# A change to a kernel

A Trainium2 kernel in Tile for eight cores. Each change is traced through the code before it is run; then its result is given, and at the end why.

## The inputs

From the reference program:

~~~python
kernel_name = 'mk_cond_resid_d1_seqx_r2_4806c4'
_drawn_inputs = setup_float32
def setup_float32(seed: int=0):
    np.random.seed(seed)
    _w = jnp.asarray
    def _rec_inputs():
        import jax
        import jax.numpy as jnp
        _rk = jax.random.key(0)
        x = 0.000341 + 1 * jax.random.normal(jax.random.fold_in(_rk, 1), (4, 1024, 512), jnp.float32)
        _lenS = 1024 - jax.random.randint(jax.random.fold_in(_rk, 7), (4,), 0, max(1, 1024 // 4) + 1, jnp.int32)
        _lenS2 = 1024 - jax.random.randint(jax.random.fold_in(_rk, 8), (4,), 0, max(1, 1024 // 4) + 1, jnp.int32)
        cond_512 = -0.003599 + 1.01223 * jax.random.normal(jax.random.fold_in(_rk, 11), (4, 256), jnp.float32)
        return (x, cond_512)
    x, cond_512 = _rec_inputs()
    def _L0_cond_setup():
        import jax, jax.numpy as jnp
        import numpy as np
        B, L, D = (8, 1024, 512)
        key = jax.random.key(0)
        k0, k1, k2, k3 = jax.random.split(key, 4)
        hidden0 = jax.random.normal(k0, (B, D // 2), dtype=jnp.float32)
        hidden1 = jax.random.normal(k1, (B, D // 2), dtype=jnp.float32)
        x = jax.random.normal(k2, (B, L, D), dtype=jnp.float32)
        W = jax.random.normal(k3, (3 * D, D), dtype=jnp.float32) * (1.0 / np.sqrt(3 * D))
        b = jnp.zeros((D,), dtype=jnp.float32)
        return {'hidden0': hidden0, 'hidden1': hidden1, 'x': x, 'W': W, 'b': b}
    _L0_cond_all = _L0_cond_setup()
    _L0_cond_in = {k: v for k, v in _L0_cond_all.items() if k in ('W', 'b')}
    del _L0_cond_all
    return {'x': x, 'cond_512': cond_512, 'L0_cond_W': _L0_cond_in['W'], 'L0_cond_b': _L0_cond_in['b']}
def setup_float32(seed=0):
    import zlib
    import numpy as np
    out = dict(_drawn_inputs(seed))
    spreads = {'L0_cond_b': (0.0, 0.1)}
    factors = {}
    for name, (base, spread) in spreads.items():
        noise = np.random.default_rng([zlib.crc32(name.encode()), seed]).standard_normal(out[name].shape)
        drawn = base * np.exp(spread * noise) if base else spread * noise
        out[name] = jnp.asarray(drawn.astype(out[name].dtype))
    for name, factor in factors.items():
        out[name] = (out[name] * factor).astype(out[name].dtype)
    return out
def setup_inputs():
    return {k: jnp.asarray(v).astype(jnp.bfloat16) for k, v in setup_float32(0).items()}
~~~

## The kernel

This version passes the check below.

~~~python
from concourse import bass, mybir
from concourse.libnrt import (
    PhysicalAddress,
    get_dma_mask_from_physical,
    logical_to_physical_core_id,
)
from concourse.masks import make_identity
BF = mybir.dt.bfloat16
F32 = mybir.dt.float32
ALU = mybir.AluOpType
AX = mybir.AxisListType
ET = mybir.EngineType
NB, L, D = 4, 1024, 512
H = D // 2
P = 128
R = 64
RC = 8
XG = [[0], [1], [2], [3]]
POOL_STORES = {(0, 0): (0, [0], 1), (1, 1): (1, [0], None)}
BYJ = [True, True, False, False]
JGROUPS = [[0], [1], [2, 3], [4, 5], [6, 7]]
TGROUPS = [[0], [1], [2, 3], [4, 5], [6, 7]]
PAIRS = [[0, 1], [4, 5], [2, 3], [6, 7]]
def input_shard_spec():
    return {
        "x": (None, ("core_a", "core_b"), None),
        "cond_512": (None, ("core_a", "core_b")),
        "L0_cond_W": (None, "hbm"),
        "L0_cond_b": ("hbm",),
    }
def _phys(arm, rank):
    return logical_to_physical_core_id(arm.logical - arm.logical % 8 + rank, arm.node_id_4)
def _mask(src, dst):
    return get_dma_mask_from_physical(src, dst)
def _popcount(m):
    return bin(m).count("1")
def kernel(tc, ins, outs):
    nc = tc.nc
    x, cond, W, b = ins["x"], ins["cond_512"], ins["L0_cond_W"], ins["L0_cond_b"]
    out = outs[0]
    nx = len(XG)
    slot_of = {}
    k = nx + 2
    for t in range(NB):
        for j in range(2) if BYJ[t] else [None]:
            for grp in JGROUPS if BYJ[t] else TGROUPS:
                if grp != [0]:
                    for r in grp:
                        slot_of[t, j, r] = k
                    k += 1
    nsems = k
    with (
        tc.tile_pool(name="const", bufs=1) as const,
        tc.tile_pool(name="work", bufs=1) as work,
        tc.tile_pool(name="psT", bufs=3, space=bass.MemoryType.PSUM) as psT,
        tc.tile_pool(name="psM", bufs=3, space=bass.MemoryType.PSUM) as psM,
        tc.tile_pool(name="psS", bufs=1, space=bass.MemoryType.PSUM) as psS,
        tc.manual_schedule(engines={ET.PE, ET.SP, ET.DVE, ET.Activation, ET.Pool}),
    ):
        xt = [const.tile([P, 2, D], BF, name=f"x{t}") for t in range(NB)]
        w2 = const.tile([P, 4, H], BF, name="w2")
        w1 = const.tile([P, 4, H], BF, name="w1")
        w3 = const.tile([P, H], BF, name="w3")
        c4 = const.tile([NB, 2, 64], BF, name="c4")
        cT = const.tile([P, NB], BF, name="cT")
        bcol = const.tile([P, 2], BF, name="bcol")
        ones = const.tile([P, RC], BF, name="ones")
        junk = const.tile([P, 512], BF, name="junk")
        ident_t = const.tile([P, P], BF, name="ident")
        ident = ident_t[:]
        F = [4 * len(gr) for gr in XG] + [2 * NB]
        PB = [const.tile([P, 4, 2, F[i]], BF if i < nx else F32, name=f"pb{i}") for i in range(nx + 1)]
        pay = [const.tile([P, F[i]], BF if i < nx else F32, name=f"pay{i}") for i in range(nx + 1)]
        O = [[const.tile([P, 2, 2, H], BF, name=f"o{t}_{g}") for g in range(4)] for t in range(NB)]
        def load_x(eng, t):
            eng.dma_start(out=xt[t][:], in_=x[t].rearrange("(p j) k -> p j k", j=2))
        nc.vector.memset(junk[:], 0.0)
        nc.vector.memset(ident, 0.0)
        nc.vector.memset(ones[:], 1.0 / L)
        def warm(n, k=512):
            for w in range(n):
                wps = psM.tile([P, 512], F32, name="ps")
                nc.tensor.matmul(wps[:, 0:k], lhsT=junk[:, 0:P], rhs=junk[:, 0:k], start=True, stop=True)
        def colsum_part(cs, i, js):
            (t,) = XG[i]
            for c in range(4):
                for j in js:
                    nc.tensor.matmul(cs[:, c, :], lhsT=xt[t][:, j, c::4], rhs=ones[:], start=(j == js[0]), stop=(j == js[-1]))
        cs0 = psS.tile([P, 4, RC], F32, name="cs")
        x0 = x[0].rearrange("(p j) k -> p j k", j=2)
        w1v = W[0:D, :].rearrange("(p c) n -> p c n", c=4)
        for arm in tc.SwitchCoreId([ET.SP, ET.PE, ET.Pool], n=128):
            h, g = arm.logical % 2, (arm.logical % 8) // 2
            nc.sync.dma_start(out=xt[0][:, h, :], in_=x0[:, h, :])
            nc.sync.dma_start(out=xt[0][:, 1 - h, :], in_=x0[:, 1 - h, :])
            nc.gpsimd.dma_start(out=w3[:], in_=W[2 * D : 3 * D, :].rearrange("(k g q) n -> g k q n", k=2, g=4)[g])
            nc.sync.dma_start(out=c4[:], in_=cond[:, :].unsqueeze(1).to_broadcast([NB, 2, 64]))
            nc.sync.dma_start(out=w2[:], in_=W[D : 2 * D, :].rearrange("(p c) n -> p c n", c=4))
            nc.sync.dma_start(out=bcol[:], in_=b[:].rearrange("(o p) -> p o", o=2), allow_slow_non_contiguous=True)
            nc.sync.dma_start(out=w1[:, 0:2, :], in_=w1v[:, 0:2, :])
            nc.sync.dma_start(out=w1[:, 2:4, :], in_=w1v[:, 2:4, :])
            warm(4)
            warm(1, 128)
            colsum_part(cs0, 0, [h])
        with tc.collective(
            replica_groups=[list(range(8))],
            shared_outs=[p[:] for p in PB] + [o[:, :, 1, :] if g == 0 else o[:] for oo in O for g, o in enumerate(oo)],
            sems=nsems,
        ) as cc:
            LS = cc.sems[nx + 1]
            make_identity(nc, ident, nomemset=True)
            pid_v = nc.vector.partition_id()
            hv = pid_v % 2
            hcol = hv * H
            xTs, pss, pbTs, pbSs, bTs, mts, late, css = {}, {}, {}, {}, {}, {}, {}, {}
            pcs = const.tile([P, 2, NB], F32, name="pcs")
            def colsum(i):
                if i == 0:
                    css[i] = cs0
                    return
                css[i] = psS.tile([P, 4, RC], F32, name="cs")
                colsum_part(css[i], i, [0] if i == 1 else [0, 1])
            def gate():
                nc.vector.memset(xt[1][0:1, 0, 0:1], 0.0)
                for arm in tc.SwitchCoreId([ET.SP], n=128):
                    for s in range(2):
                        j = s ^ (arm.logical % 2)
                        nc.sync.dma_start(out=xt[1][:, s, :], in_=x[1].rearrange("(p j) k -> p j k", j=2)[:, j, :])
                load_x(nc.sync, 2)
            def load_last():
                for arm in tc.SwitchCoreId([ET.SP], n=128):
                    if arm.logical % 8:
                        nc.sync.keepalive_nop([nc.sync.lower_ap(mts[0][:, 1, :])])
                    load_x(nc.sync, 3)
            def condT():
                tp = psT.tile([P, 4, P], BF, name="tp")
                nc.tensor.transpose(tp[:, 0, 0:NB], c4[:].rearrange("b o k -> b (o k)"), ident[0:NB, 0:NB])
                nc.scalar.copy(cT[:], tp[:, 0, 0:NB])
            def condpart():
                cs = psS.tile([P, 4, RC], F32, name="cs")[:, 0, 0 : 2 * NB]
                for oh in range(2):
                    o = cs[:, NB * oh : NB * (oh + 1)]
                    nc.tensor.matmul(o, lhsT=w3[:, oh * P : (oh + 1) * P], rhs=cT[:], start=True, stop=True)
                css[nx] = cs
            def payload(i):
                src = css[i] if i == nx else css[i][:, :, 0]
                if i in (1, 2, 3, nx):
                    nc.scalar.copy(pay[i][:], src)
                else:
                    nc.vector.tensor_copy(pay[i][:], src)
            def bcast(i):
                inc = cc.remote_dma_broadcast_einops(
                    PB[i][:].rearrange("p g h f -> p (g h) f"), pay[i][:], remote_sem=cc.sems[i], repeat="R p f -> S p R f", local_sem=LS
                )
                cc.wait_inc(cc.sems[i], inc, acquire=[PB[i][:]])
            def reduce_cond():
                nc.vector.tensor_reduce(
                    pcs[:].rearrange("p a b -> p (a b)"),
                    PB[nx][:, :, bass.ds(hv, 1), :].rearrange("p g h f -> p (h f) g"),
                    axis=AX.X,
                    op=ALU.add,
                )
            def bias_mm(i):
                gr = XG[i]
                n = len(gr)
                assert n == 1
                m = 8 if i < 2 else 4
                pbT = psS.tile([P, 2, m, R // m], F32, name="pbT")
                for oh in range(2):
                    for c in range(4):
                        part = PB[i][:, :, :, c].rearrange("p g h -> p (g h)") if i < 2 else PB[i][:, :, 0, c]
                        part = part.unsqueeze(2).to_broadcast([P, m, R // m])
                        nc.tensor.matmul(pbT[:, oh, :, :], lhsT=w2[:, c, oh * P : (oh + 1) * P], rhs=part, start=(c == 0), stop=False)
                    nc.tensor.matmul(pbT[:, oh, 0, 0:1], lhsT=ident, rhs=bcol[:, oh : oh + 1], start=False, stop=True)
                pbTs[i] = pbT
            def bias_red(i):
                pbT = pbTs[i]
                if i == 0:
                    reduce_cond()
                pbSs[i] = work.tile([P, 2], F32, name=f"pbS{i}")
                nc.vector.tensor_reduce(pbSs[i][:], pbT[:, :, :, 0], axis=AX.X, op=ALU.add)
            def bias_add(i):
                gr = XG[i]
                n = len(gr)
                pbS = pbSs[i]
                bT = work.tile([P, 2, n], BF, name=f"bT{i}")
                nc.vector.tensor_tensor(bT[:], pbS[:].unsqueeze(2), pcs[:, :, gr[0] : gr[0] + n], op=ALU.add)
                bTs[i] = bT
            def bias(i):
                bias_mm(i)
                bias_red(i)
                bias_add(i)
            def transp(t, j, cs=(0, 1, 2, 3)):
                if j == 0 and cs[0] == 0:
                    xTs[t] = work.tile([P, 4, 2, P], BF, name=f"xT{t}")
                tp = psT.tile([P, 4, P], BF, name="tp") if cs[0] == 0 else late[t, j]
                for c in cs:
                    nc.tensor.transpose(tp[:, c, :], xt[t][:, j, c::4], ident)
                late[t, j] = tp
            def unload(t, j):
                if (j == 0) != (t == 1):
                    nc.vector.tensor_copy(xTs[t][:, :, j, :], late[t, j][:])
                else:
                    nc.scalar.copy(xTs[t][:, :, j, :], late[t, j][:])
            def main(t, j, cs=(0, 1, 2, 3)):
                if (t, j) not in pss:
                    pss[t, j] = psM.tile([P, 512], F32, name="ps")
                ps = pss[t, j]
                for c in cs:
                    nc.tensor.matmul(ps[:, 0:H], lhsT=xTs[t][:, c, j, :], rhs=w1[:, c, :], start=(c == 0), stop=False)
            def finish(t, j):
                i = [k for k, gr in enumerate(XG) if t in gr][0]
                q = XG[i].index(t)
                if j == 0:
                    mts[t] = O[t][0][:, :, 0, :]
                ps = pss[t, j]
                for oh in range(2):
                    nc.tensor.matmul(
                        ps[:, oh * P : (oh + 1) * P], lhsT=bTs[i][:, oh, q : q + 1].to_broadcast([P, P]), rhs=ident, start=False, stop=(oh == 1)
                    )
            def emit(t, j):
                ps = pss[t, j]
                nc.vector.scalar_tensor_tensor(mts[t][:, j, :], ps[:, 0:H], 0.0, xt[t][:, j, bass.ds(hcol, H)], op0=ALU.max, op1=ALU.add)
            def store(arm, eng, t, grp, j):
                me = arm.pa.phys
                js = slice(0, 2) if j is None else slice(j, j + 1)
                g = grp[0] // 2
                if grp != [0]:
                    src = grp if grp[0] else grp[1:]
                    tot = sum(_popcount(_mask(_phys(arm, s), me)) for s in src)
                    h = slice(src[0] % 2, 2)
                    for jj in (0, 1) if j is None and BYJ[t] else (j,):
                        ja = js if jj is None or t == 1 else slice(jj, jj + 1)
                        cc.wait_inc(cc.sems[slot_of[t, jj, src[0]]], tot, acquire=[O[t][g][:, ja, h, :]])
                rows = out[t, g * 256 : (g + 1) * 256, :].rearrange("(p j) n -> p j n", j=2)[:, js, :]
                if grp == [0]:
                    eng.dma_start(out=rows[:, :, 0:H], in_=mts[t][:, js, :])
                elif len(grp) == 1:
                    h = grp[0] % 2
                    eng.dma_start(out=rows[:, :, h * H : (h + 1) * H], in_=O[t][g][:, js, h, :])
                else:
                    eng.dma_start(out=rows, in_=O[t][g][:, js].rearrange("p j h n -> p j (h n)"))
            def ship(t, part=None):
                js = slice(0, 2) if part is None else slice(part, part + 1)
                for arm in tc.SwitchCoreId([ET.Pool], n=128):
                    r = arm.logical % 8
                    if r == 0:
                        if (t, part) in POOL_STORES:
                            store(arm, nc.gpsimd, *POOL_STORES[t, part])
                        continue
                    flip = r % 2 if t == 1 else 0
                    dst = _phys(arm, 0)
                    pa = PhysicalAddress.from_phys(dst)
                    cc.remote_dma_fused(
                        [
                            bass.RemoteDMATransfer(
                                dma_engine_mask=_mask(arm.pa.phys, dst),
                                pieces=[
                                    (
                                        [bass.Src(mts[t][:, jj, :])],
                                        [bass.Dst(O[t][r // 2][:, jj ^ flip, r % 2, :], rid=pa.rid, pnc=pa.pnc, write_sem=cc.sems[slot_of[t, part, r]].sem)],
                                    )
                                    for jj in range(js.start, js.stop)
                                ],
                            )
                        ],
                        local_sem=LS,
                    )
            def pool_store(*a):
                for arm in tc.SwitchCoreId([ET.Pool], n=128):
                    if arm.logical % 8 == 0:
                        store(arm, nc.gpsimd, *a)
            def stores():
                order = [(0, [0], 0), (0, [1], 0), (0, [4, 5], 0), (0, [2, 3], 0)]
                order += [(0, [4, 5], 1), (0, [2, 3], 1), (0, [6, 7], None)]
                order += [(1, [1], None)] + [(1, grp, None) for grp in PAIRS[1:]]
                for t in range(2, NB):
                    order += [(t, grp, None) for grp in PAIRS]
                for arm in tc.SwitchCoreId([ET.Pool, ET.SP], n=128):
                    r = arm.logical % 8
                    me = arm.pa.phys
                    sent = (nx + 1) * nc.gpsimd.remote_dma_broadcast_local_sem_inc
                    if r == 0:
                        for k, (t, grp, j) in enumerate(order):
                            store(arm, nc.sync, t, grp, j)
                    else:
                        sent += sum(2 if bj else 1 for bj in BYJ) * _popcount(_mask(me, _phys(arm, 0)))
                    cc.wait_inc(LS, sent, acquire_for_writing=[p[:] for p in pay] + ([mts[u] for u in range(NB)] if r else []), block_collective=True)
            colsum(0)
            payload(0)
            gate()
            bcast(0)
            warm(1, 320)
            condT()
            transp(0, 0, (0, 1, 2))
            condpart()
            payload(nx)
            bcast(nx)
            transp(0, 0, (3,))
            unload(0, 0)
            transp(0, 1)
            unload(0, 1)
            bias_mm(0)
            main(0, 0, (0, 1))
            bias_red(0)
            bias_add(0)
            main(0, 0, (2, 3))
            finish(0, 0)
            emit(0, 0)
            colsum(1)
            payload(1)
            main(0, 1)
            finish(0, 1)
            emit(0, 1)
            load_last()
            bcast(1)
            ship(0, 0)
            ship(0, 1)
            transp(1, 0)
            unload(1, 0)
            transp(1, 1)
            unload(1, 1)
            bias_mm(1)
            colsum(2)
            payload(2)
            bcast(2)
            pool_store(0, [1], 1)
            bias_red(1)
            main(1, 0)
            bias_add(1)
            finish(1, 0)
            emit(1, 0)
            ship(1, 0)
            main(1, 1)
            finish(1, 1)
            emit(1, 1)
            ship(1, 1)
            transp(2, 0)
            unload(2, 0)
            transp(2, 1)
            unload(2, 1)
            bias_mm(2)
            bias_red(2)
            bias_add(2)
            main(2, 0)
            finish(2, 0)
            emit(2, 0)
            colsum(3)
            payload(3)
            bcast(3)
            main(2, 1)
            finish(2, 1)
            emit(2, 1)
            ship(2)
            transp(3, 0)
            unload(3, 0)
            transp(3, 1)
            unload(3, 1)
            bias(3)
            main(3, 0)
            finish(3, 0)
            emit(3, 0)
            main(3, 1)
            finish(3, 1)
            emit(3, 1)
            ship(3)
            stores()
            seen = [p[:] for p in PB] + [o[:] for oo in O for o in oo]
            nc.sync.keepalive_nop([nc.sync.lower_ap(ap) for ap in seen])
            nc.sync.clobber_nop([nc.sync.lower_ap(p[:]) for p in pay])
~~~

## The check

Each version is built for the chip and then run in the instruction-level simulator with its race detector on. The run must end, and the outputs must be finite and agree with the reference within bounds. A version can fail by a data race, a semaphore race, a deadlock, NaN or inf, wrong values, a read of memory that it has not written, or a refusal by the build. The simulator fills memory that was never written with NaN and refuses most reads of bytes that still belong to an earlier tile. Tile gives a tile its slot at its first write; tiles of one tag take their slots in the order in which the code first writes them, while other ready work may be reordered; a deadlock over slots is found when the kernel is built.

## Change 1, to the kernel above

~~~diff
--- before.py
+++ after.py
@@ -231,7 +231,7 @@
                     h = slice(src[0] % 2, 2)
                     for jj in (0, 1) if j is None and BYJ[t] else (j,):
                         ja = js if jj is None or t == 1 else slice(jj, jj + 1)
-                        cc.wait_inc(cc.sems[slot_of[t, jj, src[0]]], tot, acquire=[O[t][g][:, ja, h, :]])
+                        cc.wait_inc(cc.sems[slot_of[t, jj if BYJ[t] else None, src[0]]], tot, acquire=[O[t][g][:, ja, h, :]])
                 rows = out[t, g * 256 : (g + 1) * 256, :].rearrange("(p j) n -> p j n", j=2)[:, js, :]
                 if grp == [0]:
                     eng.dma_start(out=rows[:, :, 0:H], in_=mts[t][:, js, :])
@@ -274,8 +274,8 @@
                 order = [(0, [0], 0), (0, [1], 0), (0, [4, 5], 0), (0, [2, 3], 0)]
                 order += [(0, [4, 5], 1), (0, [2, 3], 1), (0, [6, 7], None)]
                 order += [(1, [1], None)] + [(1, grp, None) for grp in PAIRS[1:]]
-                for t in range(2, NB):
-                    order += [(t, grp, None) for grp in PAIRS]
+                order += [(2, [0, 1], 0), (2, [0, 1], 1)] + [(2, grp, None) for grp in PAIRS[1:]]
+                order += [(3, [0, 1], 0), (3, [0, 1], 1)] + [(3, grp, None) for grp in PAIRS[1:]]
                 for arm in tc.SwitchCoreId([ET.Pool, ET.SP], n=128):
                     r = arm.logical % 8
                     me = arm.pa.phys
~~~

### Trace

1. Hunk one: in `store`, the semaphore index changes from `slot_of[t, jj, src[0]]` to `slot_of[t, jj if BYJ[t] else None, src[0]]`; the count `tot` and the acquired slice stay. Hunk two: in `order`, for t = 2 and t = 3, the single `(t, [0, 1], None)` becomes `(t, [0, 1], 0)` and `(t, [0, 1], 1)`, while `PAIRS[1:]` follow as before. Touched: `O[2][0]`, `O[3][0]`, the semaphores for rank 1 at those t, and output rows 0 to 255 of both. No tile, tag, PSUM bank or pool changes.

2. Is the new key always present? `slot_of` is filled with j in 0, 1 for `BYJ[t]` true (t = 0, 1) and with None for t = 2, 3. For t = 0 or 1 the expression yields `jj`, which is 0 or 1 there, so nothing changes. For t = 2, `[0, 1]`, j = 0, the loop `for jj in (0, 1) if j is None and BYJ[t] else (j,)` gives one trip with jj = 0; the key becomes `(2, None, 1)`, which exists because `TGROUPS` holds `[1]`. The old expression would have raised a KeyError there. The lookup closes.

3. Are the DMA operands legal? For j = 0, `js = slice(0, 1)`, `src = [1]`, `h = slice(1, 2)` and `ja = slice(0, 1)`, so `O[2][0][:, 0:1, 1:2, :]` is acquired. The transfer reads `O[2][0][:, 0:1]` as [128, 1, 512] and writes `rows` of shape [128, 1, 512]. Shapes agree, j = 0 and j = 1 cover disjoint output rows, and both start on 128 partitions. Bounds close.

4. Who writes those bytes? The h = 0 half is `mts[t] = O[t][0][:, :, 0, :]`, written by `emit(2, 0)` and `emit(2, 1)` on VectorE, both earlier in program order, so Tile tracks them. The h = 1 half comes from rank 1 by `ship(2)`, with flip 0 since t is not 1, so jj lands at jj. Data placement closes.

5. What does rank 1 send on that semaphore? `ship(2)` has part None and makes one `remote_dma_fused` call with one `RemoteDMATransfer` of two pieces, both naming `cc.sems[slot_of[2, None, 1]].sem`. Is it raised once per transfer or once per piece? Before the change, one wait of `tot = _popcount(_mask(...))` guarded both pieces in a passing version, and the local total adds `2 if bj else 1` popcounts per t, so one per call. Had each piece contributed a full popcount, that single wait could have been met before half the data landed. The Trainium skill page on DMA says that only the full semaphore count means all data landed. The supply is therefore tot.

6. What is demanded? Let the popcount be m. On rank 0, SP reaches `(2, [0, 1], 0)` and executes `cc.wait_inc(sem, m)`. The next entry, `(2, [0, 1], 1)`, executes `cc.wait_inc(sem, m)` on the same semaphore. The definition of `wait_inc` is left out. Its name and its argument, called `inc` in `bcast`, express an increment to be waited for beyond what was already awaited. Under that reading the second call needs 2m while m arrives.

7. Does any earlier use wait twice on one semaphore? For t = 0, `[4, 5]` at j = 0 and at j = 1 use `(0, 0, 4)` and `(0, 1, 4)`; `[6, 7]` with None visits `(0, 0, 6)` and `(0, 1, 6)`; `pool_store(0, [1], 1)` uses `(0, 1, 1)` while `order` uses `(0, 0, 1)`. For t = 1 each slot is visited once, `bcast` waits once per semaphore, and LS is waited on once with the total `sent`. The changed pair is the first repeat, so no printed line shows a second wait met by the same arrivals.

8. Could another sender fill the gap? `slot_of[2, None, 1]` is owned by group `[1]` alone, and `ship(2)` runs once per core. No further increment exists. The same shape repeats at t = 3. SP of rank 0 would stop at `(2, [0, 1], 1)`, so later stores, the LS wait and the final nops are never reached.

9. Weighing: keys, shapes and data sources hold. The one fault is a second relative wait of m on a semaphore that receives m in total, met on every schedule if `wait_inc` counts cumulatively, as its name says. The remaining doubt is an absolute comparison, under which the second wait would pass at once. The forecast is a hang on rank 0's SP queue.

Verdict before the run: it deadlocks (chance of passing: 22 in 100).

### Result

The version deadlocked.

~~~text
concourse.bass_interp.DeadlockException: Deadlock detected!
 Core 0 deadlocked waiting for Sem97 (barrier_Pool_Activation_PE_DVE_SP_release), sem=0 is_ge 1 in instruction I-13227
 Core 0 deadlocked waiting for Sem96 (barrier_Pool_Activation_PE_DVE_SP_gather), sem=3 is_ge 4 in instruction I-13235
~~~

## Trying a fix

Step 6 found it: both halves of [0, 1] announce tot on one slot, while ship(2) and ship(3) each supply tot once. Core 0's gather semaphore stands at 3 of 4 and its release at 0 of 1; likely SP is missing, its j = 1 store being held. One announcement must cover both halves.

~~~diff
--- before.py
+++ after.py
@@ -230,7 +230,11 @@
                     tot = sum(_popcount(_mask(_phys(arm, s), me)) for s in src)
                     h = slice(src[0] % 2, 2)
-                    for jj in (0, 1) if j is None and BYJ[t] else (j,):
-                        ja = js if jj is None or t == 1 else slice(jj, jj + 1)
-                        cc.wait_inc(cc.sems[slot_of[t, jj if BYJ[t] else None, src[0]]], tot, acquire=[O[t][g][:, ja, h, :]])
+                    if BYJ[t]:
+                        parts = (0, 1) if j is None else (j,)
+                    else:
+                        parts = () if j == 1 else (None,)
+                    for jj in parts:
+                        ja = slice(0, 2) if jj is None or t == 1 else slice(jj, jj + 1)
+                        cc.wait_inc(cc.sems[slot_of[t, jj, src[0]]], tot, acquire=[O[t][g][:, ja, h, :]])
                 rows = out[t, g * 256 : (g + 1) * 256, :].rearrange("(p j) n -> p j n", j=2)[:, js, :]
                 if grp == [0]:
~~~

For t = 2 and t = 3 the j = 0 entry now announces tot once and acquires both j halves of rank 1's region, so the j = 1 store depends on the same count and needs no second one. Slots, senders and tiles are unchanged, and t = 0 and t = 1 keep their waits. The risk is that the second read is not ordered by the earlier acquire, but it overlaps those bytes and follows on the same queue in the same arm. Chance of passing: 91 in 100.

The patched version passed the check.

The run confirms that one announcement per slot, acquiring both j halves, serves both stores at t = 2 and t = 3; it does not show which engine was missing from the barrier, where the try says likely, and the patched version was not run on a chip. The patch cures the fault and keeps the split. It gives up no overlap, since one call raises the slot for both pieces.

## Why change 1 failed

The rule comes from what `wait_inc` does: each call announces a further count on its semaphore, and later reads of the acquired buffers, as well as the kernel's end, wait for the sum. Before the change the single `(t, [0, 1], None)` entry announced `tot` once and acquired both rows. A chip would be harmed too: the code sends no further increment, so the wait would never end (not run).

The trace in hindsight. The forecast was right. Steps 5, 6 and 8 decided it: the supply, the demand and the lack of another sender. Step 6 says SP "executes `cc.wait_inc(sem, m)`"; by default it executes nothing, and the dependent store waits. Step 6 rested on a guess from the name, as it admitted; the result closes the doubt of step 9 about "an absolute comparison". Step 8's halt of SP at the j = 1 entry fits the message, though the message does not name SP. Step 8 is wrong to count the LS wait among what SP's halt keeps from being reached: with `block_collective=True` it runs as a wait on Pool, which SP's j = 1 store does not hold.

To carry over. When one store is split into several that share a remote semaphore, add up the counts that one core announces by all its `wait_inc` calls on that slot and compare the sum with what the senders raise; where they raise it by one call's count, announce that count once, acquiring every byte from the senders that the later stores read.
